# A change to a kernel

A Trainium2 kernel in raw Bass. Each change is traced through the code before it is run; then its result is given, and at the end why.

## The inputs

From the reference program:

~~~python
kernel_name = 'mk_adaln_ffn_d1_seqx_r2_9d275b'
~~~

The reference program's inputs, by name, type and shape:

~~~text
x: float32 [16, 512, 512]
fside_16xSxS_0: float32 [16, 512, 512]
cond_64: float32 [16, 64]
mask_BxS_bk0: bool [16, 512]
L0_cond_g_in: float32 [512]
L0_cond_null_attn_bias: float32 [16]
L0_cond_Wq: float32 [512, 1024]
L0_cond_Wkv: float32 [512, 128]
L0_cond_Wo: float32 [1024, 512]
L0_cond_g_out: float32 [512]
L0_ffn_norm_weight: float32 [512]
L0_ffn_router_weight: float32 [16, 512]
L0_ffn_router_bias: float32 [16]
L0_ffn_fc1_weight: float32 [16, 2048, 512]
L0_ffn_fc1_bias: float32 [16, 2048]
L0_ffn_fc2_weight: float32 [16, 512, 2048]
L0_ffn_fc2_bias: float32 [16, 512]
~~~

## The kernel

This version passes the check below. Parts that the changes do not touch are left out, as marked.

~~~python
from contextlib import ExitStack
import concourse.bass as bass
import concourse.mybir as mybir
from concourse.alu_op_type import AluOpType as ALU
F32 = mybir.dt.float32
F32R = mybir.dt.float32r
BF16 = mybir.dt.bfloat16
I32 = mybir.dt.int32
U32 = mybir.dt.uint32
U8 = mybir.dt.uint8
I16 = mybir.dt.int16
U16 = mybir.dt.uint16
ACT = mybir.ActivationFunctionType
AX_X = mybir.AxisListType.X
P = 128
B, S, D = 16, 512, 512
# ... lines 17 to 38 left out
ATTEND_SIGNALS = {
# ... lines 40 to 42 left out
    "y_normed": 1, "kx_turned": 1, "kx_hi_done": 1, "kx_done": 1, "qx_turned": 1, "qx_hi_done": 1, "qx_done": 1,
# ... lines 44 to 70 left out
def make_lists(nc, ctx, io, keep):
    with ExitStack() as scope:
        def sb(name, shape, dt=F32):
            return scope.enter_context(nc.sbuf_tensor("lists_" + name, shape, dt))
        def sem(name):
            return ctx.enter_context(nc.semaphore("lists_" + name))
# ... lines 77 to 90 left out
        with nc.Block() as block:
            @block.sync
            def _(sp):
# ... lines 94 to 102 left out
            def _(pool):
                ident = keep["ident"]
# ... lines 105 to 114 left out
                pool.memset(ident[:, :], 0.0).then_inc(ident_done, 1)
# ... lines 116 to 118 left out
                pool.affine_select(out=ident[:, :], in_=ident[:, :], compare_op=ALU.not_equal, fill=1.0,
# ... lines 120 to 126 left out
            def _(act):
# ... lines 128 to 142 left out
            def _(dve):
# ... lines 144 to 201 left out
def attend(nc, ctx, io, keep):
    with ExitStack() as scope:
        def sb(name, shape, dt=F32):
            return scope.enter_context(nc.sbuf_tensor("attend_" + name, shape, dt))
# ... lines 206 to 243 left out
        bank = [scope.enter_context(nc.psum_tensor(f"attend_bank{n}", [P, 512], F32)) for n in range(8)]
        b_qx, b_kx, b_kv, b_kT = bank[5], bank[4], bank[0], bank[0]
        b_q, b_qT = (bank[6], bank[5]), (bank[6], bank[3])
        b_s = bank[0], bank[0], bank[7], bank[5]
        b_pT = bank[7], bank[2], bank[1], bank[3]
        b_pv = bank[2], bank[6]
        b_o, b_w, b_xnT, b_lg = bank[4], bank[5], bank[7], bank[1]
# ... lines 251 to 259 left out
        kx_turned, kx_hi_done, kx_done = sem("kx_turned"), sem("kx_hi_done"), sem("kx_done")
# ... lines 261 to 286 left out
        ident, half = keep["ident"], keep["half"]
# ... lines 288 to 306 left out
        def is_last(edge, on, o):
            return edge and on(o) and not on(o + 1)
        def out_bank(edge, on, o):
            if is_last(edge, on, o):
                return bank[3]
            if edge and on(o) and not on(o + 3):
                return b_o if not on(o + 2) else bank[0]
# ... lines 314 to 320 left out
        with nc.Block() as block:
            @block.sync
            def _(sp):
# ... lines 324 to 383 left out
                def turn(j, on, upto, edge):
# ... lines 385 to 390 left out
                    if on(-4):
                        weights_in(j - 4, is_last(edge, on, -4))
# ... lines 393 to 414 left out
            def _(pool):
# ... lines 416 to 507 left out
                def turn(j, on, upto, edge):
# ... lines 509 to 512 left out
                    if on(-5) and not is_last(edge, on, -5):
# ... lines 514 to 516 left out
                    if on(-5) and not is_last(edge, on, -5):
# ... lines 518 to 522 left out
                    if on(-5) and not is_last(edge, on, -5):
# ... lines 524 to 540 left out
                    if on(-6) and not is_last(edge, on, -6):
# ... lines 542 to 544 left out
                    if on(-4) and not is_last(edge, on, -4):
# ... lines 546 to 550 left out
            def _(act):
# ... lines 552 to 563 left out
                def key_rows(n):
                    free(act, kv_ready, n)
                    copy(n, flat(kx_hi[:, :, :]), b_kx[:, :], kx_turned, kx_hi_done)
# ... lines 567 to 634 left out
                def turn(j, on, upto, edge):
# ... lines 636 to 653 left out
                    if is_last(edge, on, -3):
# ... lines 655 to 659 left out
                    if on(-3) and not is_last(edge, on, -3):
# ... lines 661 to 695 left out
            def _(dve):
# ... lines 697 to 716 left out
                def key_rows(n):
                    rest(n, flat(kx_lo[:, :, :]), b_kx[:, :], flat(kx_hi[:, :, :]), kx_hi_done, kx_done)
# ... lines 719 to 834 left out
                def turn(j, on, upto, edge):
# ... lines 836 to 841 left out
                    if is_last(edge, on, -4):
# ... lines 843 to 849 left out
                    if is_last(edge, on, -5):
                        logits_elsewhere(j - 8)
                        at = number(dve, j - 7, 5, NT)
                    if on(-4):
                        scale_new(j - 4, 0, is_last(edge, on, -4))
                    if is_last(edge, on, -4):
# ... lines 856 to 860 left out
                    if on(-4):
                        scale_new(j - 4, 1, is_last(edge, on, -4))
                    if is_last(edge, on, -4):
# ... lines 864 to 909 left out
                    if is_last(edge, on, -6):
# ... lines 911 to 915 left out
                    if on(-7) and not is_last(edge, on, -5):
# ... lines 917 to 920 left out
                        keep_logits(j - 7, at)
                turns(dve, turn)
            @block.tensor
            def _(pe):
                def turned(n, out, source, parts, ready, signal):
                    done(pe, ready, n)
                    for k in range(parts):
                        last = nc.tensor.transpose(out[:, k * P:(k + 1) * P], source(k), ident[:, :])
                    last.then_inc(signal, 1)
                def key_rows(n):
                    turned(n, b_kx, lambda k: k_n[:, k * P:(k + 1) * P], KD, k_normed, kx_turned)
                def query_rows(n):
                    turned(n, b_qx, lambda k: q_n[:, k * P:(k + 1) * P], KD, q_normed, qx_turned)
                def keys_values(n):
                    if isinstance(n, int) and n == 0:
                        pe.wait_ge(keep["lo_done"], 2 * KD)
                    done(pe, kx_done, n)
                    for k in range(KD):
                        last = matmul3(nc, b_kv[:, 0:3 * DH], (kx_hi[:, k, :], kx_lo[:, k, :]),
                                       (keep["wkv_hi"][:, k, :], keep["wkv_lo"][:, k, :]), k == 0, k == KD - 1)
                    last.then_inc(kv_ready, 1)
                def keys_turned(n):
                    turned(n, b_kT, lambda k: kkv[:, 0:P], 1, kv_kept, k_turned)
                def queries(n, a):
                    if isinstance(n, int) and n == 0:
                        pe.wait_ge(keep["lo_done"], KD)
                    done(pe, qx_done, n)
                    cols = slice(a * 512, (a + 1) * 512)
                    for k in range(KD):
                        last = matmul3(nc, b_q[a][:, :], (qx_hi[:, k, :], qx_lo[:, k, :]),
                                       (keep["wq_hi"][:, k, cols], keep["wq_lo"][:, k, cols]), k == 0, k == KD - 1)
                    last.then_inc(q_ready[a], 1)
                def queries_turned(n, a):
                    turned(n, b_qT[a], lambda k: flat(q[:, :, :])[:, (4 * a + k) * P:(4 * a + k + 1) * P], 4,
                           q_kept[a], q_turned[a])
                def scores(n, c):
                    done(pe, kT_done, n)
                    done(pe, qT_done[c // 2], n)
                    for m in range(GH // 2):
                        g = c * GH // 2 + m
                        last = matmul3(nc, b_s[c][:, 2 * m * P:2 * (m + 1) * P], (qT_hi[:, g, :], qT_lo[:, g, :]),
                                       (flat(kT_hi[:, :, :]), flat(kT_lo[:, :, :])), True, True)
                    last.then_inc(scored[c], 1)
                def probs_turned(n, c):
                    turned(n, b_pT[c], lambda k: sc[:, c * GH + k, :], GH, probs_ready[c], pT_turned[c])
                def products(n, b):
                    done(pe, v_done, n)
                    done(pe, pT_done[2 * b], n)
                    done(pe, pT_done[2 * b + 1], n)
                    for t in range(2):
                        place = slice(DH - t * DH, 3 * DH - t * DH)
                        heads = slice(8 * b + t, 8 * b + 8, 2)
                        last = matmul3(nc, b_pv[b][:, :], (v_hi[:, place], v_lo[:, place]),
                                       (pT_hi[:, heads, :], pT_lo[:, heads, :]), t == 0, t == 1)
                    last.then_inc(pv_ready[b], 1)
                def weights_turned(n):
                    done(pe, weight_ready, n)
                    nc.tensor.transpose(b_w[0:4 * KO, 0:P], weight[:, :, :, :].rearrange("p t w g -> p (t w g)"),
                                        ident[:, :]).then_inc(weight_turned, 1)
                def project(n, out, ks=range(KO)):
                    if isinstance(n, int) and n == 0:
                        pe.wait_ge(wo_done, 3)
                    done(pe, oT_done[0], n)
                    done(pe, oT_done[1], n)
                    for k in ks:
                        last = matmul3(nc, out[:, :], (oT_hi[:, k, :], oT_lo[:, k, :]),
                                       (keep["wo_hi"][:, k, :], keep["wo_lo"][:, k, :]), k == 0, k == KO - 1)
                    if KO - 1 in ks:
                        last.then_inc(proj_ready, 1)
                def rows_turned(n):
                    turned(n, b_xnT, lambda k: xn[:, k * P:(k + 1) * P], KD, xn_ready, xn_turned)
                def logits(n):
                    done(pe, xnT_copied, n)
                    for k in range(KD):
                        last = nc.tensor.matmul(b_lg[:, 0:E], xnT[:, k, :], keep["router_wT"][:, k, :],
                                                start=(k == 0), stop=(k == KD - 1))
                    last.then_inc(logit_ready, 1)
                pe.wait_ge(begun, 1 + CONSTANTS)
                def keep_going(times, out):
                    for _ in range(times):
# ... lines 1001 to 1006 stand in the diff
                            pe.wait_ge(biased[1], upto(-3))
                            pe.wait_ge(kv_kept, upto(-2))
                        pe.wait_ge(kT_done, upto(-2))
                        scores(j - 2, 0)
                    if on(-2):
                        if edge:
                            pe.wait_ge(biased[3], upto(-3))
                            pe.wait_ge(qx_done, upto(-1))
                            pe.wait_ge(q_kept[1], upto(-1))
                        pe.wait_ge(weight_copied, upto(-3))
                        scores(j - 2, 3)
                    if on(-1):
                        if edge:
                            pe.wait_ge(qT_done[1], upto(-2))
                        pe.wait_ge(pT_done[3], upto(-3))
                        queries_turned(j - 1, 1)
                    if on(-2):
                        if edge:
                            pe.wait_ge(biased[2], upto(-3))
                            pe.wait_ge(xnT_copied, upto(-7))
                        pe.wait_ge(pT_done[0], upto(-3))
                        scores(j - 2, 2)
                    if on(-2):
                        if edge:
                            pe.wait_ge(biased[1], upto(-3))
                            pe.wait_ge(kv_kept, upto(-2))
                            pe.wait_ge(kT_done, upto(-2))
                        pe.wait_ge(biased[0], upto(-2))
                        scores(j - 2, 1)
                    if on(0):
                        if edge:
                            pe.wait_ge(qx_done, upto(-1))
# ... lines 1039 to 1044 stand in the diff
                    if on(-1):
                        if edge:
                            pe.wait_ge(qT_done[0], upto(-2))
                            pe.wait_ge(pv_scaled[1], upto(-4))
                        pe.wait_ge(q_kept[0], upto(-1))
                        queries_turned(j - 1, 0)
                    if is_last(edge, on, -5):
                        keep_going(13, bank[0])
                    if on(-5) and not is_last(edge, on, -3):
                        if edge and not is_last(edge, on, -5):
                            pe.wait_ge(y_normed, upto(-7) if is_last(edge, on, -4) else upto(-6))
                        pe.wait_ge(kx_done, upto(-1))
                        project(j - 5, out_bank(edge, on, -5))
                    if is_last(edge, on, -6):
                        keep_going(27, bank[0])
                    if on(-7):
                        if edge:
# ... lines 1062 to 1067 stand in the diff
                            pe.wait_ge(kT_done, upto(-2))
# ... lines 1069 to 1074 stand in the diff
                        pe.wait_ge(pT_done[1], upto(-3))
                        products(j - 3, 0)
                    if on(-3):
                        if edge:
                            pe.wait_ge(pv_scaled[1], upto(-4))
                            pe.wait_ge(q_kept[0], upto(-1))
                        pe.wait_ge(qT_done[0], upto(-1))
                        products(j - 3, 1)
                    if on(0):
                        if edge:
                            pe.wait_ge(q_kept[1], upto(-1))
                            pe.wait_ge(weight_copied, upto(-3))
                            pe.wait_ge(biased[3], upto(-2))
                        pe.wait_ge(qx_done, upto(0))
                        queries(j, 1)
                    if on(-6):
                        if edge:
                            pe.wait_ge(xnT_copied, upto(-7))
                            pe.wait_ge(pT_done[0], upto(-3))
                        pe.wait_ge(biased[2], upto(-2))
# ... lines 1095 to 1100 stand in the diff
                        pe.wait_ge(qT_done[1], upto(-1))
                        probs_turned(j - 2, 3)
                    if on(0):
                        if edge:
                            pe.wait_ge(kx_done, upto(-1))
                        pe.wait_ge(y_normed, upto(-5))
                        key_rows(j)
                    if on(-2):
                        if edge:
                            pe.wait_ge(pT_done[2], upto(-3))
                        pe.wait_ge(logits_kept, upto(-7))
                        probs_turned(j - 2, 2)
                    if is_last(edge, on, -2):
# ... lines 1114 to 1119 stand in the diff
                        pe.wait_ge(pv_scaled[0], upto(-3))
                        probs_turned(j - 2, 1)
                    if on(-1):
                        if edge:
                            pe.wait_ge(kT_done, upto(-2))
                            pe.wait_ge(biased[0], upto(-2))
                            pe.wait_ge(biased[1], upto(-2))
                        pe.wait_ge(kv_kept, upto(-1))
                        keys_turned(j - 1)
                    if on(-2):
                        if edge:
                            pe.wait_ge(pT_done[0], upto(-3))
                            pe.wait_ge(biased[2], upto(-2))
                        pe.wait_ge(xnT_copied, upto(-6))
                        probs_turned(j - 2, 0)
                    if on(0):
                        if edge:
                            pe.wait_ge(q_kept[0], upto(-1))
                            pe.wait_ge(qT_done[0], upto(-1))
                        pe.wait_ge(pv_scaled[1], upto(-3))
                        queries(j, 0)
                    if on(-2):
                        if edge:
                            pe.wait_ge(weight_copied, upto(-3))
                            pe.wait_ge(biased[3], upto(-2))
                            pe.wait_ge(qx_done, upto(0))
                        pe.wait_ge(q_kept[1], upto(0))
                        weights_turned(j - 2)
                    if is_last(edge, on, -2):
                        project(j - 4, bank[0], range(5, KO))
                turns(pe, turn)
        with nc.Block() as block:
            @block.sync
            def _(sp):
                for s in cleared[0::5]:
                    sp.sem_clear(s)
            @block.gpsimd
            def _(pool):
                for s in cleared[1::5]:
                    pool.sem_clear(s)
            @block.scalar
            def _(act):
                for s in cleared[2::5]:
                    act.sem_clear(s)
            @block.vector
            def _(dve):
                for s in cleared[3::5]:
                    dve.sem_clear(s)
            @block.tensor
            def _(pe):
                for s in cleared[4::5]:
                    pe.sem_clear(s)
def route_and_experts(nc, ctx, io, keep):
    HALF = CAP // 2
    Q = FT // 2
    G = E * Q
    A11, A12, A22, S1, S2, S3, S4 = range(7)
    B11, B22, B21, T1, T3, T2, T4 = range(7)
    RAW_B12, RAW_B11, RAW_B22, RAW_B21 = range(4)
    J = NT // (P // E)
    L = P // E
    W = J * P
    HW = W // 2
    ROUNDS = 16
    HALVES = ROUNDS // 2
    CHUNK = 64
    HIGH = 2.0 ** 16
    LA, LB = 32, CAP // 32
    WHOLE = 1.5 * 2 ** 23
    SOURCE, TOKEN = range(2)
    with ExitStack() as scope:
        scope.enter_context(nc.allow_low_precision(reason="counts are whole numbers up to 1024"))
        def sb(name, shape, dt=F32):
            return scope.enter_context(nc.sbuf_tensor("experts_" + name, shape, dt))
        def sem(name):
            return ctx.enter_context(nc.semaphore("experts_" + name))
        def bank(name):
            return scope.enter_context(nc.psum_tensor("experts_" + name, [P, 512], F32))
        w1_raw = sb("w1_raw", [P, 2, 4, 2 * P])
        s_raw = sb("s_raw", [P, 2, 4, 2 * P])
# ... lines 1200 to 1243 left out
        b_a, b_b, b_c = bank("b_a"), bank("b_b"), bank("b_c")
        b_y = [bank(f"b_y{c}") for c in range(CT)]
        b_turn = bank("b_turn")
# ... lines 1247 to 1272 left out
        same_i, same, before = p1_copy[:, 0:P].bitcast(I32), p1_copy[:, P:2 * P], p5_copy[:, 0:P]
# ... lines 1274 to 1276 left out
        b_met, b_gt, b_eq = b_a, b_b, b_c
        b_spread = b_a
        b_b11, b_b21, b_b12, b_b22 = b_y[0], b_y[1], b_b, b_turn
# ... lines 1280 to 1305 left out
        def searched(n):
            return high if n == 0 else packed if n < HALVES else clamped
        def step_of(n):
            return 4.0 ** (HALVES - 1 - n % HALVES)
        def limits(n):
            return limit[0] if n < HALVES else limit[1]
# ... lines 1312 to 1331 left out
        with nc.Block(no_gpsimd_drain=True) as block:
            @block.sync
            def _(sp):
# ... lines 1335 to 1382 left out
            def _(pool):
# ... lines 1384 to 1503 left out
            def _(act):
# ... lines 1505 to 1631 left out
                with act.Fori(0, E - 1) as e:
                    side = act.snap((e + 1) % 2)
                    for q in range(1, Q):
                        middle, end = (), ()
                        if q == 4:
                            middle = (lambda: x_copy(e + 1, 0, b_c),)
                            end = (lambda: x_copy(e + 1, 1, b_turn),)
                        elif q == 5:
                            middle = (lambda: x_copy(e + 1, 2, b_c),)
                            end = (lambda: x_copy(e + 1, 3, b_turn),)
# ... lines 1642 to 1654 left out
            def _(dve):
# ... lines 1656 to 1708 left out
                def name_first():
                    dve.wait_ge(list_summed, 1)
                    nc.vector.tensor_copy(first_x[:, :, :].rearrange("a f b -> a (f b)"), b_turn[0:LA, 0:2 * LB]).then_inc(first_read, 1)
# ... lines 1712 to 1720 left out
                def name(n):
                    dve.wait_ge(list_summed, n + 1)
                    nc.vector.tensor_copy(name_odd[:, :], b_turn[LA:2 * LA, 2 * LB:4 * LB]).then_inc(name_ready, 1)
                    dve.wait_ge(name_ready, 3 * n - 2)
                    nc.vector.tensor_tensor(name_f[:, :], b_turn[0:LA, 0:2 * LB], name_odd[:, :], ALU.add).then_inc(name_ready, 1)
# ... lines 1726 to 1781 left out
                def period(q, g, ahead=True, middle=(), end=()):
# ... lines 1783 to 1788 left out
                    nc.vector.tensor_tensor(h[:, 0, 0:HALF], p1_copy[:, :], b_c[:, 0:HALF], ALU.add)\
# ... lines 1790 to 1850 left out
                def search(r):
                    last_hi, last_lo = r == HALVES - 1, r == ROUNDS - 1
# ... lines 1853 to 1877 left out
                    if last_hi or last_lo:
                        step.step(nc.vector.scalar_tensor_tensor(found[r // HALVES][:, :], steps[:, :], step_of(r) * unit, base[:, :],
# ... lines 1880 to 1889 left out
                step.inc(nc.vector.tensor_copy(ident_r[:, :], keep["ident"][:, :]))
# ... lines 1891 to 1901 left out
                step.inc(nc.vector.tensor_scalar(limit[1][:, :], ladder[:, :], step_of(HALVES), -32768.5,
# ... lines 1903 to 1914 left out
                for r in range(HALVES):
# ... lines 1916 to 1919 left out
                for r in range(HALVES, ROUNDS):
# ... lines 1921 to 1983 left out
                def of_expert(e, side):
                    first = isinstance(e, int)
                    for q in range(1, Q):
# ... lines 1987 to 2001 left out
                        elif q == 4:
                            middle = (lambda: x_first(e + 1, 0, b_c),)
                            end = (lambda: x_first(e + 1, 1, b_turn),)
                            if first:
                                end += (lambda: hot(e + 2, 2), lambda: hot(e + 2, 3))
                        elif q == 5:
                            middle = (lambda: x_others(e + 1, 0, b_c),)
                            end = (lambda: x_others(e + 1, 1, b_turn),)
# ... lines 2010 to 2027 left out
            def _(pe):
                def make_list(n):
                    first = isinstance(n, int) and n == 0
                    if not first:
                        pe.wait_ge(hot_ready, 4 + n)
                        for t in range(0, NT, 2):
                            last = nc.tensor.matmul(b_turn[0:2 * LA, 0:4 * LB], hot_a[:, t:t + 2, :].rearrange("p t a -> p (t a)"),
                                                    named[:, t:t + 2, :, :].rearrange("p t f b -> p (t f b)"),
                                                    start=(t == 0), stop=(t == NT - 2))
                    for t in range(NT if first else 0):
                        if first and t % (NT // 2) == 0:
                            half = t // (NT // 2) + 1
                            if half == 2:
                                keep_going(6, b_c)
                            pe.wait_ge(hot_ready, 2 * half)
                            pe.wait_ge(first_part, half)
                        last = nc.tensor.matmul(b_turn[0:LA, 0:2 * LB], hot_a[:, t, :],
# ... lines 2045 to 2047 left out
                def turn(n, k, target):
                    if k == 0:
                        pe.wait_ge(rows_in, n * CT * 16)
                    for i, c in enumerate((2, 3, 0, 1)):
                        last = nc.tensor.transpose(target[:, i * P:(i + 1) * P], rows[:, c, k * P:(k + 1) * P],
                                                   keep["ident"][:, :])
                    last.then_inc(x_turned, 1)
                def product(target, slot, w, side, x, first, last_in):
                    for k in range(2):
                        cols = slice(k * P, (k + 1) * P)
                        left_hi, left_lo = w1_hi[:, slot, w, cols], w1_lo[:, slot, w, cols]
                        right_hi = x_hi[:, bass.ds(side, 1), x, k, :].rearrange("p o t -> p (o t)")
                        right_lo = x_lo[:, bass.ds(side, 1), x, k, :].rearrange("p o t -> p (o t)")
                        for i, (left, right) in enumerate(((left_hi, right_hi), (left_hi, right_lo), (left_lo, right_hi))):
                            last = nc.tensor.matmul(target[:, 0:HALF], left, right, start=first and k == 0 and i == 0,
                                                    stop=last_in and k == 1 and i == 2, skip_group_check=True)
                    last.then_inc(product_done, 1)
                def fc2(e, q, f, c):
                    slot = q % 2
                    if f == 0 and q == 0:
                        pe.wait_ge(y_based, e * CT + c + 1)
                    cols = slice(c * P, (c + 1) * P)
                    last = matmul3(nc, b_y[c][:, :], (h_hi[:, slot, f, cols], h_lo[:, slot, f, cols]),
                                   (w2_hi[:, slot, f * D:(f + 1) * D], w2_lo[:, slot, f * D:(f + 1) * D]),
                                   q == 0 and f == 0, q == Q - 1 and f == 1)
                    if f == 1 and c == CT - 1:
                        last.then_inc(fc2_done, 1)
                    elif f == 1 and q == Q - 1:
                        last.then_inc(y_ready, 1)
                def fc2_first(e, q, g):
                    pe.wait_ge(w2_lo_done, g + 1)
                    pe.wait_ge(h_lo_done, g * 2 + 1)
                    fc2(e, q, 0, 0)
                    pe.wait_ge(h_lo_done, g * 2 + 2)
                    fc2(e, q, 1, 0)
                def period(e, q, g, side, rows=None, after_c0=None, after_p4=None, turned=None):
                    slot = q % 2
                    if rows is not None:
                        pe.wait_ge(gelu_done, g * 3)
                    if q == 0:
                        pe.wait_ge(x_lo_ready, (e - 1) * 2 + 1)
                    pe.wait_ge(w1_lo_done, g * 2 + 1)
                    product(b_a, slot, A11, side, B11, True, False)
                    if q == 0:
                        pe.wait_ge(x_lo_ready, (e - 1) * 2 + 2)
                    pe.wait_ge(w1_lo_done, g * 2 + 2)
                    product(b_b, slot, S1, side, T1, True, False)
                    if turned is not None:
                        turned()
                    product(b_c, slot, A12, side, B21, True, True)
                    if rows is not None:
                        fc2_first(rows[0], rows[1], g - 1)
                    pe.wait_ge(copy_done, g * 3 + 1)
                    product(b_a, slot, S2, side, T2, False, False)
                    if rows is not None:
                        fc2(*rows, 0, 1)
                    if after_c0 is not None:
                        after_c0()
                    pe.wait_ge(copy_done, g * 3 + 2)
                    product(b_b, slot, S4, side, B22, False, True)
                    pe.wait_ge(copy_done, g * 3 + 3)
                    product(b_a, slot, S3, side, T3, False, False)
                    if rows is not None:
                        fc2(*rows, 1, 1)
                        fc2(*rows, 0, 2)
                    pe.wait_ge(sum_done, g * 3 + 3)
                    product(b_a, slot, A22, side, T4, False, True)
                    if after_p4 is not None:
                        after_p4()
                    if rows is not None:
                        fc2(*rows, 1, 2)
                        fc2(*rows, 0, 3)
                        fc2(*rows, 1, 3)
                def turn_next(n, k, g):
                    if k % 2 == 0:
                        pe.wait_ge(sum_done, g * 3 + 1)
                    elif k == 1:
                        pe.wait_ge(list_ready, 2 * n)
                    else:
                        pe.wait_ge(t_ready, n * 8 + 2)
                    turn(n, k, b_c if k % 2 == 0 else b_turn)
                def list_after(n):
                    pe.wait_ge(t_ready, n * 8)
                    make_list(n)
                def keep_going(times, out):
                    for _ in range(times):
                        nc.tensor.matmul(out[:, 0:3 * P], same_r, whole, start=True, stop=True)
                def stay_warm(times):
# ... lines 2136 to 2141 stand in the diff
                    last = nc.tensor.transpose(b_val[j // 4][:, (j % 4) * P:(j % 4 + 1) * P],
                                               lg[:, j * P:(j + 1) * P], keep["ident"][:, :])
# ... lines 2144 to 2150 stand in the diff
                        for c in range(W // CHUNK):
                            nc.tensor.matmul(b_met[:, k * CHUNK:(k + 1) * CHUNK], same_b,
                                             reached_d[:, k * W + c * CHUNK:k * W + (c + 1) * CHUNK],
                                             start=c == 0, stop=c == W // CHUNK - 1)
# ... lines 2155 to 2170 stand in the diff
                pe.wait_ge(flag_ready, 1)
                for j in range(J):
                    nc.tensor.matmul(b_pos[j // 4][:, (j % 4) * P:(j % 4 + 1) * P], flag_g[:, j * P:(j + 1) * P],
                                     ident_r, start=j % 4 == 0, stop=False, skip_group_check=True)
                keep_going(3, b_turn)
                for j in range(J):
                    if j % 4 == 0:
                        pe.wait_ge(flag_ready, j // 4 + 2)
                    last = nc.tensor.matmul(b_pos[j // 4][:, (j % 4) * P:(j % 4 + 1) * P], flag_e[:, j * P:(j + 1) * P],
                                            ident_r, start=False, stop=j % 4 == 3, skip_group_check=True)
                    if j % 4 == 3:
                        last.then_inc(pos_turned, 1)
                pe.sem_inc(fc2_done, 1)
                keep_going(18, b_c)
                make_list(0)
                pe.wait_ge(spread_ready, 2)
                pe.wait_ge(first_read, 1)
                for n in range(LB // CT):
# ... lines 2189 to 2198 stand in the diff
                        at = (k % 2) * HALF + (c % 2) * P
                        last = nc.tensor.transpose(target[:, at:at + P], rows[:, c, k * P:(k + 1) * P], keep["ident"][:, :])
                        if c % 2 == 1 and k % 2 == 1:
                            last.then_inc(x_turned, 1)
                pe.wait_ge(w1_lo_done, 1)
                pe.wait_ge(first_lo, 1)
                product(b_a, 0, A11, 0, B11, True, False)
                pe.wait_ge(first_lo, 2)
                product(b_c, 0, A12, 0, B21, True, True)
                pe.wait_ge(first_raw_ready, 3)
                stay_warm(8)
                pe.wait_ge(w1_lo_done, 2)
                pe.wait_ge(first_lo, 3)
                product(b_b, 0, S1, 0, T1, True, False)
                pe.wait_ge(first_hi, 5)
                stay_warm(5)
                pe.wait_ge(copy_done, 1)
                pe.wait_ge(first_lo, 4)
                product(b_a, 0, S2, 0, T2, False, False)
                pe.wait_ge(copy_done, 2)
                pe.wait_ge(first_lo, 5)
                product(b_b, 0, S4, 0, B22, False, True)
                pe.wait_ge(copy_done, 3)
                pe.wait_ge(first_lo, 6)
                product(b_a, 0, S3, 0, T3, False, False)
                stay_warm(4)
                pe.wait_ge(sum_done, 3)
                pe.wait_ge(first_lo, 7)
                product(b_a, 0, A22, 0, T4, False, True)
                def of_expert(e, side, next_side):
                    first = isinstance(e, int)
                    for q in range(1, Q):
                        after_c0, after_p4, turned = None, None, None
                        if first and q == 2:
                            after_c0 = lambda: make_list(1)
                        elif q in (4, 5):
                            after_c0 = lambda: turn_next(e + 1, (q - 4) * 2, e * Q + q)
                            if q == 5:
                                turned = lambda: pe.wait_ge(t_ready, (e + 1) * 8 + 1)
                            after_p4 = lambda: turn_next(e + 1, (q - 4) * 2 + 1, e * Q + q)
                        elif q == 6:
                            after_c0 = lambda: list_after(e + 2)
                            turned = lambda: pe.wait_ge(t_ready, (e + 1) * 8 + 5)
                        period(e, q, e * Q + q, side, (e, q - 1), after_c0, after_p4, turned)
                    period(e + 1, 0, e * Q + Q, next_side, (e, Q - 1))
                of_expert(0, 0, 1)
                with pe.Fori(1, E - 1) as e:
                    of_expert(e, pe.snap(e % 2), pe.snap((e + 1) % 2))
                for q in range(1, Q):
                    period(E - 1, q, (E - 1) * Q + q, (E - 1) % 2, (E - 1, q - 1))
                fc2_first(E - 1, Q - 1, G - 1)
                for c in range(1, CT):
                    for f in range(2):
                        fc2(E - 1, Q - 1, f, c)
def program(nc, io):
    ctx = ExitStack()
    with ctx:
        def sb(name, shape, dt=F32):
            return ctx.enter_context(nc.sbuf_tensor(name, shape, dt))
        keep = {
            "ident": sb("ident", [P, P]),
            "logits": sb("logits", [P, NT + 1, E]),
            "unseen": sb("unseen_tiles", [P, NT]),
            "xn_filled": ctx.enter_context(nc.semaphore("xn_filled")),
            "xn_dram": nc.dram_tensor("xn_dram", [(NT + 1) * P, D], F32).ap(),
            "meta_dram": nc.dram_tensor("meta_dram", [N, E], F32).ap(),
            "weight_dram": nc.dram_tensor("weight_dram", [4 * KO, P], F32).ap(),
            "kl_dram": nc.dram_tensor("kl_dram", [NPAIR, KCOLS], I32).ap(),
        }
        with ExitStack() as scope:
            def sa(name, shape, dt=F32):
                return scope.enter_context(nc.sbuf_tensor(name, shape, dt))
            keep |= {
                "half": sa("half", [P, 1]),
                "causal": sa("causal", [P, 2, P]),
                "hidden": sa("hidden", [P, NT + 1, P], BF16),
                "has_key": sa("has_key", [P, NT]),
                "kl": sa("kl_row", [1, NPAIR * KCOLS], I32),
                "wq_hi": sa("wq_hi", [P, KD, H * DH], F32R), "wq_lo": sa("wq_lo", [P, KD, H * DH], F32R),
                "wkv_hi": sa("wkv_hi", [P, KD, 3 * DH], F32R), "wkv_lo": sa("wkv_lo", [P, KD, 3 * DH], F32R),
# ... lines 2279 to 2286 left out
                "hi_done": scope.enter_context(nc.semaphore("hi_done")),
                "lo_done": scope.enter_context(nc.semaphore("lo_done")),
                "lists_done": scope.enter_context(nc.semaphore("lists_done")),
                "const_in": scope.enter_context(nc.semaphore("const_in")),
                "consts_ready": scope.enter_context(nc.semaphore("consts_ready")),
                "setup_step": scope.enter_context(nc.semaphore("setup_step")),
                "raw_in": [scope.enter_context(nc.semaphore(n)) for n in ("wkv_in", "wq_in")],
# ... lines 2294 to 2348 left out
~~~

## The check

Each version is built for the chip and then run in the instruction-level simulator with its race detector on. The run must end, and the outputs must be finite and agree with the reference within bounds. A version can fail by a data race, a semaphore race, a deadlock, NaN or inf, wrong values, a read of memory that it has not written, or a refusal by the build. The simulator fills memory that was never written with NaN and refuses most reads of bytes that still belong to an earlier tile.

## Change 1, to the kernel above

~~~diff
--- before.py
+++ after.py
@@ -1001,6 +1001,8 @@
                         nc.tensor.transpose(out[:, 0:P], ident[:, :], ident[:, :])
                 keep_going(55, bank[1])
                 def turn(j, on, upto, edge):
+                    if edge and on(0) and j == 2:
+                        keep_going(26, bank[1])
                     if on(-2):
                         if edge:
                             pe.wait_ge(biased[0], upto(-3))
@@ -1039,6 +1041,8 @@
                             pe.wait_ge(q_kept[1], upto(-1))
                             pe.wait_ge(weight_copied, upto(-3))
                         pe.wait_ge(biased[3], upto(-2))
+                        if edge and j == 1:
+                            keep_going(19, bank[1])
                         query_rows(j)
                         if edge and j == 0:
                             keep_going(8, bank[1])
@@ -1062,6 +1066,11 @@
                             pe.wait_ge(logits_kept, upto(-8))
                         pe.wait_ge(pT_done[2], upto(-3))
                         logits(j - 7)
+                    if edge and on(0) and j == 1:
+                        keep_going(7, bank[1])
+                    if edge and on(0) and j == 4:
+                        pe.wait_ge(kx_done, upto(-1))
+                        keep_going(16, b_kx)
                     if on(-1):
                         if edge:
                             pe.wait_ge(kv_kept, upto(-2))
@@ -1069,6 +1078,10 @@
                             pe.wait_ge(biased[0], upto(-2))
                         pe.wait_ge(biased[1], upto(-2))
                         keys_values(j - 1)
+                    if edge and on(0) and j == 2:
+                        keep_going(14, bank[1])
+                    if edge and on(0) and j == 3:
+                        keep_going(15, b_kx)
                     if on(-3):
                         if edge:
                             pe.wait_ge(pv_scaled[0], upto(-4))
@@ -1095,6 +1108,8 @@
                         if is_last(edge, on, -6):
                             keep_going(18, bank[0])
                         rows_turned(j - 6)
+                    if edge and on(0) and j == 2:
+                        keep_going(20, bank[1])
                     if on(-2):
                         if edge:
                             pe.wait_ge(pT_done[3], upto(-3))
@@ -1114,6 +1129,8 @@
                         pe.wait_ge(biased[0], upto(-2))
                         pe.wait_ge(biased[1], upto(-2))
                         project(j - 4, bank[0], range(0, 5))
+                    if is_last(edge, on, -1):
+                        keep_going(14, bank[0][:, 2 * P:3 * P])
                     if on(-2):
                         if edge:
                             pe.wait_ge(pT_done[1], upto(-3))
@@ -2136,6 +2153,8 @@
                     for _ in range(times):
                         nc.tensor.matmul(b_turn[:, 0:HALF], w1_lo[:, 0, 0, 0:P], w1_lo[:, 0, 0, :], start=True, stop=True)
                 whole = h_lo[:, 0, 0, 0:3 * P]
+                for _ in range(16):
+                    nc.tensor.transpose(b_turn[:, 0:P], keep["ident"][:, :], keep["ident"][:, :])
                 for j in range(J):
                     if j % 4 == 0:
                         pe.wait_ge(lg_ready, j // 4 + 1)
@@ -2144,7 +2163,7 @@
                     if j % 4 == 3:
                         last.then_inc(val_turned, 1)
                 pe.wait_ge(same_ready, 4)
-                keep_going(16, b_turn)
+                keep_going(22, b_turn)
                 for n in range(ROUNDS):
                     for k in range(2):
                         pe.wait_ge(counted_d, 2 * n + k + 1)
@@ -2155,16 +2174,16 @@
                     pe.wait_ge(counted_a, n + 1)
                     nc.tensor.matmul(b_met[:, 2 * CHUNK:3 * CHUNK], same_h, count_a[:, :], start=True, stop=True).then_inc(summed, 1)
                     if n < ROUNDS - 1:
-                        keep_going(6, b_turn)
+                        keep_going(14 if n == HALVES - 1 else 6, b_turn)
                 pe.wait_ge(before_ready, 1)
                 pe.wait_ge(iota_ready, 8)
                 nc.tensor.matmul(b_gt[:, 0:1], same, share[:, :], start=True, stop=False)
                 nc.tensor.matmul(b_eq[:, 0:1], same, share[:, :], start=True, stop=False)
-                keep_going(12, b_turn)
+                keep_going(18, b_turn)
                 pe.wait_ge(gt_ranked, 1)
                 nc.tensor.matmul(b_gt[:, 0:1], before, rank_g[:, W - 1:W], start=False, stop=True).then_inc(gt_summed, 1)
                 nc.tensor.matmul(b_eq[:, 0:1], same, rank_g[:, W - 1:W], start=False, stop=False)
-                keep_going(8, b_turn)
+                keep_going(12, b_turn)
                 pe.wait_ge(eq_ranked, 1)
                 nc.tensor.matmul(b_eq[:, 0:1], before, rank_e[:, W - 1:W], start=False, stop=True).then_inc(eq_summed, 1)
                 keep_going(2, b_turn)
@@ -2189,10 +2208,10 @@
                     last = nc.tensor.matmul(b_spread[:, 0:2 * CT], spread_to[:, n, :], first_x[:, :, n * CT:(n + 1) * CT],
                                             start=n == 0, stop=n == LB // CT - 1)
                 last.then_inc(first_spread, 1)
-                keep_going(24, b_c)
+                keep_going(27, b_c)
                 for c in range(CT):
                     if c > 0:
-                        keep_going(3, b_c)
+                        keep_going(11 if c == 1 else 3, b_c)
                     pe.wait_ge(first_rows[c], 16)
                     for k in range(KD):
                         target = ((b_b11, b_b21), (b_b12, b_b22))[c // 2][k // 2]
~~~

### Trace

1. The diff, hunk by hunk.
 - Attend PE, start of `turn`, j == 2: 26 dummy transposes into bank[1].
 - Before `query_rows`, j == 1: 19 into bank[1].
 - After `logits`: 7 into bank[1] at j == 1. At j == 4, a wait on `kx_done`, then 16 into `b_kx` (bank[4]).
 - After `keys_values`: 14 into bank[1] at j == 2, and 15 into `b_kx` at j == 3.
 - Before `probs_turned(j - 2, 3)`: 20 into bank[1] at j == 2.
 - Before `probs_turned(j - 2, 1)` in the turn where `is_last(edge, on, -1)`: 14 into `bank[0][:, 2 * P:3 * P]`.
 - Experts PE: 16 transposes of `keep["ident"]` into `b_turn` at the start. Counts then change: 16 to 22, 6 to 14 in one round, 12 to 18, 8 to 12, 24 to 27, and 3 to 11 for c == 1.

2. Operands. The attend dummy is `nc.tensor.transpose(out[:, 0:P], ident[:, :], ident[:, :])`: both inputs are fp32 in SBUF and the output is PSUM. With the sliced argument, the output is columns 256 to 383 of a 512-column bank. That is in bounds and legal for TensorE. No semaphore is incremented, so no count moves.

3. Does bank[1] hold live data at j = 1 or 2? Its users are `b_pT[2]` and `b_lg`. `probs_turned(j - 2, 2)` first runs at j = 2, after `key_rows(j)`. `logits(j - 7)` first runs at j = 7. At j = 1 neither has run. At j = 2 the batches of 26, 14 and 20 all precede `probs_turned(0, 2)` in the PE stream, the last standing before `probs_turned(0, 3)`. No other engine has been given bank[1] to read. The Trainium skill's TensorE page says matmuls start and complete in program order, so the real transposes overwrite the dummies. Closed.

4. Does the j = 3 batch overwrite key rows not yet read? `b_kx` was filled by `key_rows(2)` in turn 2. ACT copies it and signals `kx_hi_done`. DVE's `rest` takes that signal, reads `b_kx` and signals `kx_done`. In turn 3, `keys_values(2)` begins with `done(pe, kx_done, n)`. The helper body is omitted, but this call is the printed data dependency for kx_hi and kx_lo. With it, both readers of tile 2 are finished. The dummies follow, and `key_rows(3)` comes later in the turn.

5. At j = 4 the batch comes before `keys_values(3)`, so that call cannot protect it. The line `pe.wait_ge(kx_done, upto(-1))` does: it covers tile 3. The other user of bank[4], `b_o`, starts with `project(j - 5, ...)` at j = 5. At the beginning `out_bank`'s end-of-stream case does not apply. That wait closes the place.

6. The register case of `j == 2` is guarded by `edge and`, which short-circuits in a steady turn. Numbers 1 to 4 belong to the opening turns, where `on(0)` holds.

7. The last-tile batch. With T tiles, `is_last(edge, on, -1)` holds at j = T. The order on PE for bank[0] in that turn is:
 - `scores(T-2, 0)`, then `scores(T-2, 1)`.
 - A wait on `biased[1]`, then `keys_values(T-1)`, which writes columns 0 to 3*DH - 1 and increments `kv_ready`.
 - The new 14 transposes into columns 256 to 383.
 - `pe.wait_ge(kv_kept, upto(-1))`, then `keys_turned(T-1)` into columns 0 to 127.
 The preceding `if is_last(edge, on, -2)` block belongs to turn T+1, so its waits do not help here.

8. Question: do earlier score readers still hold bank[0]? In an edge turn `keys_values` is preceded by `biased[0]` and `biased[1]`, both `upto(-2)`, covering tile T-2. They are finished.

9. Question: is the evacuation of `b_kv` for tile T-1 finished? That reader is released by `kv_ready`, and its completion is what `kv_kept` reports. The `kv_kept` wait for T-1 stands after the new batch. The waits between `keys_values(T-1)` and the batch are:
 - `pv_scaled[0]` and `pT_done[1]` for older tiles, plus the data waits of `products`.
 - `q_kept[0]` and `qT_done[0]` for T-1, whose inputs were issued before `keys_values`.
 - `xnT_copied`, `pT_done[0]` and `biased[2]` of T-2.
 - `qT_done[1]` of T-1, `probs_ready[3]`, `pT_done[2]`, `logits_kept` and `probs_ready[2]`.
 None names `kv_kept` for T-1. One of them could imply it through engine order, but the ACT and DVE turn bodies that would decide this are left out. The printed steady schedule puts an explicit `kv_kept, upto(-1)` just before `keys_turned`, which points to it being not yet implied there.

10. Do disjoint columns settle it? The kv product uses columns below 3*DH and the dummy uses 256 and up, so with DH = 64 no byte is shared. The Trainium skill's PSUM page says a TensorE write together with a VectorE or ScalarE read in one bank and quadrant collides even at disjoint columns. The transposes write all 128 partitions, hence every quadrant that the reader uses. Different columns keep the values intact but supply no ordering. The suspicion stays open and leans to a bank conflict.

11. Accumulation bits. A dummy starting on bank[0] may clear its bits, but the kv accumulation has stopped and `keys_turned` is a fresh transpose. In bank[4] and bank[1] the next users also start fresh. No value changes.

12. Experts start. `keep["ident"]` was made in the lists phase, and attend, ended by blocks, already used it. `b_turn` has no reader queued at the experts block's start: its first printed readers wait on `list_summed` or later signals. `lg` transposes follow in PE order. No unwritten read arises.

13. Changed counts. The 22 follow `same_ready` 4, as the 16 did. The 14 occur at n = 7, between rounds, in `b_turn`, while sums are in `b_met`. The 18 and 12 go to `b_turn` while the open groups are in `b_gt` and `b_eq`, separate banks. The 27 and 11 go to `b_c`, before the later `product(b_c, ...)`. The c == 1 batch sits where 3 already wrote to the same bank, so its footprint is unchanged.

14. Weighing. No deadlock, shape or space fault appears. The j = 3 and j = 4 writes are closed by `kx_done`. The one place without a printed closing wait is the 14 transposes into bank[0] between `kv_ready` and `kv_kept` of the last tile. The forecast is a PSUM bank conflict, with real uncertainty because the evacuating engine's order is not printed.

Verdict before the run: it fails with a data race (chance of passing: 45 in 100).

### Result

The version failed with a data race.

~~~text
PsumBankConflict: PSUM bank conflict (core 0): Activation READ(attend_bank0) and the earlier PE WRITE(attend_bank0) both use PSUM bank 0, partitions 0-31, and nothing orders them: the earlier instruction is PE instruction #2325 and engine Activation is only synchronized with PE instructions through #2299.
Prior Instruction I-7102 :  PE Matmult out=[dt.float32@attend_bank0_set+256:[[512, 128], [1, 128]]] in=[dt.float32@ident_set:[[128, 128], [1, 128]], dt.float32@ident_set:[[128, 128], [1, 128]]] start_tensor_calc=True stop_tensor_calc=True is_transpose=True tile_size=(128, 128) tile_position=(0, 0) 
Current Instruction I-3845 : ACT Activation wait:S[attend_kv_ready0]>=R[Activation_tmp_3751] out=[dt.float32@attend_kkv_set:[[192, 128], [1, 192]]] in=[dt.float32@attend_bank0_set:[[512, 128], [1, 192]], 0, 1, 0] func=ActivationFunctionType.Copy  update:S[attend_kv_kept0]++1
~~~

## Trying a fix

Steps 9 and 10 found it: PE #2325, a dummy transpose at column 256 of bank 0, follows the `kv_ready` increment, while Activation reads 192 columns and is synchronized only through #2299. The repair puts the batch behind `kv_kept` for that tile, as `keys_turned` is.

~~~diff
--- before.py
+++ after.py
@@ -1130,6 +1130,4 @@
                         pe.wait_ge(biased[1], upto(-2))
                         project(j - 4, bank[0], range(0, 5))
-                    if is_last(edge, on, -1):
-                        keep_going(14, bank[0][:, 2 * P:3 * P])
                     if on(-2):
                         if edge:
@@ -1143,4 +1141,6 @@
                             pe.wait_ge(biased[1], upto(-2))
                         pe.wait_ge(kv_kept, upto(-1))
+                        if is_last(edge, on, -1):
+                            keep_going(14, bank[0][:, 2 * P:3 * P])
                         keys_turned(j - 1)
                     if on(-2):
~~~

The 14 transposes now stand where `keys_turned` already writes bank 0 under the same `kv_kept` wait, so the Activation read precedes them. The earlier score readers are covered by the `biased` waits. No semaphore count or space changes, and the next transpose overwrites nothing live. The remaining risk is a second conflict hidden behind this one, mainly in the experts phase, whose left-out readers cannot be checked; its printed targets look free. Chance of passing: 88 in 100.

The patched version passed the check.

The run confirms that the batch, placed behind the `kv_kept` wait, no longer meets Activation's read; the patched version was not run on a chip. It cures the fault and adds no wait. It gives up dummy work before that wait and before `probs_turned(j - 2, 1)`. `bank[2]`, just ahead of that call and behind its `pT_done[1]` and `pv_scaled[0]` waits, is likely another place; no run tested it.

## Why change 1 failed

The rule that decides the case is in the Trainium skill's PSUM page: accesses of different engines must be ordered by bank and quadrant, not by address.

Before the change, the next PE write to `bank[0]` after `keys_values` was `keys_turned`, behind the `kv_kept` wait.

A chip would be harmed if the two overlap: the PSUM page reports `PSUM_COLLISION` and wrong data for the reader, even at disjoint columns. Not run on a chip.

The trace in hindsight. The trace's forecast was right. Steps 9 and 10 decided it, and the result settles step 9's doubt, which rested on the left-out ACT and DVE turn bodies: no engine order stood in for the missing wait.

Step 10 is false in "Different columns keep the values intact": the PSUM page says colliding readers mostly get wrong data, disjoint columns included. Step 9's "`xnT_copied`, `pT_done[0]` and `biased[2]` of T-2" is false for the first two: at j = T they are `upto(-7)` and `upto(-3)`, tiles T-7 and T-3. Its list of waits is also incomplete: it omits `pv_scaled[1]` (`upto(-4)`), `pT_done[3]` (`upto(-3)`) and the `xn_ready` wait of `rows_turned`; none of them names `kv_kept` either. Step 13 counts `b_gt` among the open groups for the 12 as well; the matmul into `b_gt` before that batch has `stop=True`, so only the group in `b_eq` is open there. The banks are separate either way.

Step 4's `done` helper is left out, and so are the banks of `b_val` and `b_pos`, which steps 12 and 13 do not name although the `b_turn` batches stand next to writes into them. The patched version passed with those batches unchanged.

To carry over. When dummy matmuls are added to keep the PE busy, check every other engine's reads and writes of the target's PSUM bank in the quadrants that the dummy writes, and find what orders each of them before or after the dummy; unused columns give no protection.
